# Peeling the first trip of the pipelined loops, dropping waits for zero, and loading window block numbers ten at a time on the Vector engine

A Trainium2 kernel in raw Bass, reviewed for correctness before it was run.

## The reference

~~~python
import numpy as np
import jax
import jax.numpy as jnp
def _softmax(x, axis=-1):
    return jax.nn.softmax(x, axis=axis)
def _gelu(x):
    return jax.nn.gelu(x, approximate=True)
def _silu(x):
    return jax.nn.silu(x)
def _sigmoid(x):
    return jax.nn.sigmoid(x)
def _layernorm(x, axis=-1, eps=1e-05):
    m = jnp.mean(x, axis=axis, keepdims=True)
    v = jnp.var(x, axis=axis, keepdims=True)
    return (x - m) / jnp.sqrt(v + eps)
def _scatter_add(tgt, idx, src, axis=0):
    return tgt.at[idx].add(src)
def _segment_sum(src, seg, n):
    return jax.ops.segment_sum(src, seg, n)
kernel_name = 'mk_rec_standalone_d1_rec_r8_705aee'
def setup_inputs(seed: int=0):
    np.random.seed(seed)
    _w = jnp.asarray
    def _rec_inputs():
        import jax
        import jax.numpy as jnp
        _rk = jax.random.key(seed)
        r_input = jax.random.randint(jax.random.fold_in(_rk, 1), (512, 200), 23, 149997, jnp.int32)
        return r_input
    r_input = _rec_inputs()
    def _L0_rec_setup():
        import jax, jax.numpy as jnp
        import numpy as np
        NTOKEN = 18750
        NINP = 64
        NHID = 2 * NINP
        NEDGE = 300000
        B, L = (64, 200)
        def gcn_conv(x, W, b, src, dst, n):
            h = x @ W
            deg = jnp.zeros((n,), h.dtype).at[dst].add(1.0) + 1.0
            dinv = jax.lax.rsqrt(deg)
            norm = dinv[src] * dinv[dst]
            agg = jax.ops.segment_sum(h[src] * norm[:, None], dst, num_segments=n)
            return agg + h * (dinv * dinv)[:, None] + b
        key = jax.random.key(seed)
        ks = jax.random.split(key, 8)
        def xavier(k, shape):
            scale = (2.0 / (shape[0] + shape[1])) ** 0.5
            return scale * jax.random.normal(k, shape, jnp.float32)
        emb = xavier(ks[0], (NTOKEN, NINP)).at[0].set(0.0)
        W1 = xavier(ks[1], (NINP, NHID))
        b1 = jnp.zeros((NHID,), jnp.float32)
        W2 = xavier(ks[2], (NHID, NINP))
        b2 = jnp.zeros((NINP,), jnp.float32)
        edge_index = jax.random.randint(ks[3], (2, NEDGE), 0, NTOKEN, dtype=jnp.int32).astype(jnp.int64)
        inp = jax.random.randint(ks[4], (B, L), 0, NTOKEN, dtype=jnp.int32).astype(jnp.int64)
        input_timestamp = jax.random.randint(ks[5], (B, L), 0, 37500, dtype=jnp.int32).astype(jnp.int64)
        return {'emb': emb, 'W1': W1, 'b1': b1, 'W2': W2, 'b2': b2, 'input': inp, 'input_timestamp': input_timestamp, 'edge_index': edge_index}
    _L0_rec_all = _L0_rec_setup()
    _L0_rec_in = {k: v for k, v in _L0_rec_all.items() if k in ('emb', 'W1', 'b1', 'W2', 'b2', 'input_timestamp', 'edge_index')}
    del _L0_rec_all
    return {'r_input': r_input, 'L0_rec_emb': _L0_rec_in['emb'], 'L0_rec_W1': _L0_rec_in['W1'], 'L0_rec_b1': _L0_rec_in['b1'], 'L0_rec_W2': _L0_rec_in['W2'], 'L0_rec_b2': _L0_rec_in['b2'], 'L0_rec_input_timestamp': _L0_rec_in['input_timestamp'], 'L0_rec_edge_index': _L0_rec_in['edge_index']}
def reference(r_input, L0_rec_emb, L0_rec_W1, L0_rec_b1, L0_rec_W2, L0_rec_b2, L0_rec_input_timestamp, L0_rec_edge_index):
    import jax
    import jax.numpy as jnp
    def _L0_rec_ref(emb, W1, b1, W2, b2, input, input_timestamp, edge_index):
        import jax, jax.numpy as jnp
        import numpy as np
        NTOKEN = 18750
        NINP = 64
        NHID = 2 * NINP
        NEDGE = 300000
        B, L = (64, 200)
        def gcn_conv(x, W, b, src, dst, n):
            h = x @ W
            deg = jnp.zeros((n,), h.dtype).at[dst].add(1.0) + 1.0
            dinv = jax.lax.rsqrt(deg)
            norm = dinv[src] * dinv[dst]
            agg = jax.ops.segment_sum(h[src] * norm[:, None], dst, num_segments=n)
            return agg + h * (dinv * dinv)[:, None] + b
        src, dst = (edge_index[0], edge_index[1])
        h = gcn_conv(emb, W1, b1, src, dst, NTOKEN)
        nodes = gcn_conv(h, W2, b2, src, dst, NTOKEN)
        b_, l_ = input.shape
        return nodes[input.reshape(-1)].reshape(b_, l_, NINP)
    y = _L0_rec_ref(L0_rec_emb, L0_rec_W1, L0_rec_b1, L0_rec_W2, L0_rec_b2, r_input, L0_rec_input_timestamp, L0_rec_edge_index)
    return y
_drawn_inputs = setup_inputs
def setup_inputs(seed=0):
    import zlib
    import numpy as np
    out = dict(_drawn_inputs(seed))
    spreads = {'L0_rec_b1': (0.0, 0.1), 'L0_rec_b2': (0.0, 0.1)}
    factors = {'L0_rec_emb': 8.0, 'L0_rec_W1': 8.0}
    for name, (base, spread) in spreads.items():
        noise = np.random.default_rng([zlib.crc32(name.encode()), seed]).standard_normal(out[name].shape)
        drawn = base * np.exp(spread * noise) if base else spread * noise
        out[name] = jnp.asarray(drawn.astype(out[name].dtype))
    for name, factor in factors.items():
        out[name] = (out[name] * factor).astype(out[name].dtype)
    return out
~~~

## The kernel before

This version passed the check below.

~~~python
from contextlib import ExitStack
import concourse.bass as bass
from concourse import mybir
ALU = mybir.AluOpType
ACT = mybir.ActivationFunctionType
AX = mybir.AxisListType
F32 = mybir.dt.float32
BF16 = mybir.dt.bfloat16
I32 = mybir.dt.int32
I16 = mybir.dt.int16
P = 128
NODES, F, HID, EDGES = 18750, 64, 128, 300000
BATCH, SEQ = 512, 200
REQS = BATCH * SEQ
RT = REQS // P
OG = 20
BLOCKS = -(-NODES // P)
BB = 8
NBATCH = 19
PADB = BB * NBATCH
FULLB = NODES // P
TAIL = NODES - FULLB * P
PARTS = 3
ROW = PARTS * F
CHUNKS, SB = 5, 16
COLS = (1 << SB) // P
ALL = CHUNKS * COLS
EP = 125
EC = EDGES // EP
CE = EC // CHUNKS
OFF = 2
KSHIFT = 15
PADKEY = float(2 ** 127)
TG = 20
HT = TG // 2
GROUPS = -(-(-(-EC * EP // CHUNKS // P)) * CHUNKS // TG)
TILES = GROUPS * TG
W = 2
HB = EC // TG
def gcn_program(nc, r_input, emb, w1, b1, w2, b2, edges, out):
    table = nc.dram_tensor("table", (PADB * P, ROW), BF16, kind="Internal").ap()
    nodes = nc.dram_tensor("nodes", (NODES, F), F32, kind="Internal").ap()
    ctx = ExitStack()
    with ctx:
        def sb(name, shape, dt):
            return ctx.enter_context(nc.sbuf_tensor(name, shape, dt))
        def sem(name):
            return ctx.enter_context(nc.semaphore(name))
        acc = sb("acc", [P, PADB * F], F32)
        acc3 = acc[:, :].rearrange("p (b f) -> p b f", f=F)
        raw = sb("raw", [P, 3 * EC], I32)
        dst_raw, src_raw = raw[0:EP, 0:EC], raw[0:EP, EC:2 * EC]
        dlo = raw[0:EP, 2 * EC:2 * EC + EC // 2].bitcast(BF16)
        dhi = raw[0:EP, 2 * EC + EC // 2:3 * EC].bitcast(BF16)
        skey = raw[:, 0:TILES]
        sidx = sb("sidx", [P, TILES], I32)
        sdst = raw[:, EC:EC + TILES]
        rel = raw[:, 2 * EC:2 * EC + TILES // 2].bitcast(BF16)
        sblk = raw[:, 2 * EC + EC // 2:2 * EC + EC // 2 + TILES // 2].bitcast(BF16)
        k_a = sb("k_a", [P, ALL], F32)
        k_b = sb("k_b", [P, ALL], F32)
        sgn_t = sb("sgn_t", [P, 7, P], BF16)
        sgn_l = sb("sgn_l", [P, SB - 7, COLS], BF16)
        it_i = sb("it_i", [P, COLS], I32)
        it_x = sb("it_x", [P, COLS], I32)
        it_y = sb("it_y", [P, COLS], I32)
        iorep = sb("iorep", [P, W * P, HT], BF16)
        oh = sb("oh", [P, 2, (P + BLOCKS) * HT], BF16)
        ohw = oh[:, 0, 0:W * P * HT].rearrange("p (j t) -> p j t", t=HT)
        ring = sb("ring", [P, TG, ROW], BF16)
        gidx = sb("gidx", [P, TG], I32)
        tab = sb("tab", [P, 2, BB, ROW], BF16)
        res = sb("res", [P, 2, BB * F], F32)
        stage = sb("stage", [P, BB * F], F32)
        zt = sb("zt", [P, BB * F], F32)
        tnode = sb("tnode", [P, BB * F], F32)
        blo = sb("blo", [1, TILES], I16)
        span = sb("span", [1, TILES], I16)
        gspan = sb("gspan", [1, GROUPS], I16)
        dinv = sb("dinv", [P, PADB], F32)
        deg = sb("deg", [P, PADB], F32)
        nwt = sb("nwt", [P, PADB], F32)
        colf = sb("colf", [P, P], F32)
        rowf = sb("rowf", [P, 1], F32)
        ident = sb("ident", [P, P], F32)
        sel = sb("sel", [P, 2, P], BF16)
        zero = sb("zero", [P, BLOCKS], BF16)
        zf = sb("zf", [P, P], F32)
        w1s = sb("w1s", [F, HID], F32)
        w1t = sb("w1t", [HID, P], F32)
        w2s = sb("w2s", [HID, F], F32)
        b1s = sb("b1s", [HID, 1], F32)
        b1r = sb("b1r", [HID, P], F32)
        b2r = sb("b2r", [P, F], F32)
        w12 = sb("w12", [P, P], F32)
        c12 = sb("c12", [P, F], F32)
        req = sb("req", [P, RT], I32)
        oidx = sb("oidx", [P, 2, OG], I32)
        xblk = sb("xblk", [P, PADB], F32)
        xdst = sb("xdst", [P, 1], I32)
        xdsf = sb("xdsf", [P, 1], F32)
        xoh = sb("xoh", [P, P], BF16)
        psum = [ctx.enter_context(nc.psum_tensor(f"ps{i}", [P, 512], F32)) for i in range(8)]
        emb_in = sem("emb_in")
        edge_in = sem("edge_in")
        w_in = sem("w_in")
        req_in = sem("req_in")
        iotas = sem("iotas")
        const = sem("const")
        hist_oh = sem("hist_oh")
        hist_mm = sem("hist_mm")
        step = sem("step")
        deg_ready = sem("deg_ready")
        root = sem("root")
        scaled = sem("scaled")
        part_act = sem("part_act")
        part_pool = sem("part_pool")
        tab_out = [sem(f"tab_out{s}") for s in range(2)]
        stage_done = sem("stage_done")
        k_stage = sem("k_stage")
        tr_l = sem("tr_l")
        tr_t = sem("tr_t")
        ev_l = sem("ev_l")
        ev_t = sem("ev_t")
        prep = sem("prep")
        bc = sem("bc")
        sorted_ready = sem("sorted_ready")
        idx_ready = sem("idx_ready")
        gathered = [sem(f"gathered{u}") for u in range(TG)]
        oh_ready = sem("oh_ready")
        mm_done = sem("mm_done")
        added = sem("added")
        x_oh = sem("x_oh")
        x_mm = sem("x_mm")
        x_chain = sem("x_chain")
        held = sem("held")
        setup_mm = sem("setup_mm")
        node_st = sem("node_st")
        node_tr = sem("node_tr")
        node_zt = sem("node_zt")
        node_mm = sem("node_mm")
        rows_ready = sem("rows_ready")
        nodes_out = sem("nodes_out")
        out_idx = sem("out_idx")
        got = [sem(f"got{s}") for s in range(2)]
        out_done = [sem(f"out_done{s}") for s in range(2)]
        block = ctx.enter_context(nc.Block())
        def batches(eng, body):
            with eng.Fori(0, NBATCH // 2) as i:
                for s in range(2):
                    body(i * 2 + s, s, i)
            body(NBATCH - 1, 0, NBATCH // 2)
        FREE_MM, FREE_PS = TG, 4
        NPS = 4
        phases = range(8, SB + 1)
        steps = [("sign", 0, k_b, k_a, 0)]
        turns = []
        turned = []
        done, cur, other = 1, k_a, k_b
        for k in range(1, SB + 1):
            if 1 < k < 8:
                steps.append(("sign", k - 1, cur, other, done))
                done, cur, other = done + 1, other, cur
            for bit in range(k - 1, -1, -1):
                fresh = k >= 8 and bit in (k - 1, 6)
                if fresh:
                    turns.append((done, cur))
                    cur, other = other, cur
                    steps.append(("from_l" if bit == k - 1 else "from_t", k, None, cur, 0))
                    if bit == 6:
                        turned.append(cur)
                stride = 1 << (bit - 7 if bit >= 7 else bit)
                steps.append(("exchange", stride, cur, other, 0 if fresh else done))
                done, cur, other = done + 2, other, cur
        turns.append((done, cur))
        def turn(pe, src, signal):
            for c in range(CHUNKS):
                for q in range(COLS // P):
                    mm = pe.transpose(psum[c][:, q * P:(q + 1) * P],
                                      src[:, c * COLS + q * P:c * COLS + (q + 1) * P], ident[:, :])
                mm.then_inc(signal, 1)
        class Count:
            def __init__(self, eng, name):
                self.eng, self.reg = eng, eng.alloc_register(name)
                eng.reg_mov(self.reg, 0)
            def add(self):
                self.eng.reg_add(self.reg, self.reg, 1)
            def value(self):
                return self.eng.snap(self.reg, min_val=0, max_val=1 << 24)
        @block.sync
        def _(sp):
            sp.dma_start(dst_raw, edges[1].rearrange("(p j) -> p j", p=EP)).then_inc(edge_in, 16)
            sp.dma_start(src_raw, edges[0].rearrange("(p j) -> p j", p=EP)).then_inc(edge_in, 16)
            sp.dma_start(w1s[:, :], w1).then_inc(w_in, 16)
            sp.dma_start(w2s[:, :], w2).then_inc(w_in, 16)
            sp.dma_start(b1s[:, :], b1.rearrange("(h a) -> h a", a=1)).then_inc(w_in, 16)
            sp.dma_start(b2r[:, :], b2.rearrange("(a f) -> a f", a=1).to_broadcast([P, F])).then_inc(w_in, 16)
            sp.dma_start(req[:, :], r_input.rearrange("a b -> (a b)").rearrange("(p t) -> p t", p=P)).then_inc(req_in, 16)
            sp.wait_ge(const, 1)
            sp.dma_start(acc3[:, 0:FULLB, :], emb[0:FULLB * P, :].rearrange("(b p) f -> p b f", p=P)).then_inc(emb_in, 16)
            sp.dma_start(acc3[0:TAIL, FULLB, :], emb[FULLB * P:NODES, :]).then_inc(emb_in, 16)
            for layer in range(2):
                def store(g, s, i):
                    sp.wait_ge(part_act, PARTS * (g + 1 + layer * NBATCH))
                    rows = table[bass.ds(g * (BB * P), BB * P), :].rearrange("(b p) f -> p b f", p=P)
                    sp.dma_start(rows, tab[:, s, :, :]).then_inc(tab_out[s], 16)
                batches(sp, store)
            sp.wait_ge(rows_ready, 1)
            sp.dma_start(nodes[0:FULLB * P, :].rearrange("(b p) f -> p b f", p=P), acc3[:, 0:FULLB, :]).then_inc(nodes_out, 16)
            sp.dma_start(nodes[FULLB * P:NODES, :], acc3[0:TAIL, FULLB, :]).then_inc(nodes_out, 16)
            rows = out.rearrange("a b f -> (a b) f").rearrange("(p t) f -> p (t f)", p=P)
            with sp.Fori(0, RT // OG // 2) as i:
                for s in range(2):
                    sp.wait_ge(got[s], (i + 1) * (16 * OG))
                    sp.dma_start(rows[:, bass.ds((i * 2 + s) * (OG * F), OG * F)],
                                 acc[:, s * OG * F:(s + 1) * OG * F]).then_inc(out_done[s], 16)
            for s in range(2):
                sp.wait_ge(out_done[s], 16 * (RT // OG // 2))
        @block.gpsimd
        def _(pool):
            pool.iota(it_i[:, :], pattern=[[1, COLS]], base=0, channel_multiplier=0).then_inc(iotas, 1)
            pool.iota(it_x[:, 0:P], pattern=[[1, P]], base=0, channel_multiplier=P).then_inc(iotas, 1)
            pool.iota(it_y[:, 0:1], pattern=[[1, 1]], base=0, channel_multiplier=1).then_inc(iotas, 1)
            pool.iota(iorep[:, :, :], pattern=[[1, W * P], [0, HT]], base=0, channel_multiplier=0,
                      allow_small_or_imprecise_dtypes=True).then_inc(iotas, 1)
            for layer in range(2):
                def rest(g, s, i):
                    b = g + layer * NBATCH
                    x = acc[:, bass.ds(g * (BB * F), BB * F)].rearrange("p (b f) -> p b f", f=F)
                    r = [res[:, n, :].rearrange("p (b f) -> p b f", f=F) for n in range(2)]
                    pool.wait_ge(part_act, b * PARTS + 1)
                    pool.tensor_tensor(r[0], x, tab[:, s, :, 0:F], ALU.subtract).then_inc(part_pool, 1)
                    pool.wait_ge(part_pool, b * 2 + 1)
                    pool.wait_ge(part_act, b * PARTS + 2)
                    pool.tensor_tensor(r[1], r[0], tab[:, s, :, F:2 * F], ALU.subtract).then_inc(part_pool, 1)
                batches(pool, rest)
                pool.wait_ge(tab_out[0], 16 * (NBATCH // 2 + 1) * (layer + 1))
                pool.wait_ge(tab_out[1], 16 * (NBATCH // 2) * (layer + 1))
                with pool.Fori(0, GROUPS) as i:
                    for u in range(TG):
                        if u % HT == 0:
                            pool.wait_ge(idx_ready, (i + layer * GROUPS) * 2 + (u // HT + 1))
                            pool.sem_inc(held, 1)
                        pool.indirect_dma_start(
                            out=ring[:, u, :], out_offset=None, in_=table,
                            in_offset=bass.IndirectOffsetOnAxis(ap=gidx[:, u:u + 1], axis=0)).then_inc(gathered[u], 16)
            pool.wait_ge(nodes_out, 32)
            with pool.Fori(0, RT // OG // 2) as i:
                for s in range(2):
                    pool.wait_ge(out_idx, i * 2 + (s + 1))
                    pool.wait_ge(out_done[s], i * 16)
                    pool.sem_inc(held, 1)
                    for t in range(OG):
                        pool.indirect_dma_start(
                            out=acc[:, (s * OG + t) * F:(s * OG + t + 1) * F], out_offset=None, in_=nodes,
                            in_offset=bass.IndirectOffsetOnAxis(ap=oidx[:, s, t:t + 1], axis=0)).then_inc(got[s], 16)
            for s in range(2):
                pool.wait_ge(got[s], 16 * OG * (RT // OG // 2))
        @block.scalar
        def _(act):
            act.wait_ge(deg_ready, 1)
            act.activation(nwt[:, :], deg[:, :], ACT.Sqrt).then_inc(root, 1)
            for layer in range(2):
                def parts(g, s, i):
                    b = g + layer * NBATCH
                    x = acc[:, bass.ds(g * (BB * F), BB * F)].rearrange("p (b f) -> p b f", f=F)
                    r = [res[:, n, :].rearrange("p (b f) -> p b f", f=F) for n in range(2)]
                    if layer == 0:
                        act.wait_ge(scaled, 1)
                    else:
                        act.wait_ge(node_st, 1 + g * 3 + 3)
                    if layer == 0:
                        act.wait_ge(tab_out[s], i * 16)
                    else:
                        act.wait_ge(tab_out[s], (i + (NBATCH // 2 + 1 - s)) * 16)
                    act.activation(tab[:, s, :, 0:F], x, ACT.Copy).then_inc(part_act, 1)
                    act.wait_ge(part_pool, b * 2 + 1)
                    act.activation(tab[:, s, :, F:2 * F], r[0], ACT.Copy).then_inc(part_act, 1)
                    act.wait_ge(part_pool, b * 2 + 2)
                    act.activation(tab[:, s, :, 2 * F:3 * F], r[1], ACT.Copy).then_inc(part_act, 1)
                if layer == 0:
                    batches(act, parts)
                    for n, dst in enumerate(turned):
                        for c in range(CHUNKS):
                            act.wait_ge(tr_t, n * CHUNKS + c + 1)
                            act.activation(dst[:, c * COLS:(c + 1) * COLS], psum[c][:, 0:COLS], ACT.Copy).then_inc(ev_t, 1)
                else:
                    def nodes_t(g, s, i):
                        act.wait_ge(node_tr, g + 1)
                        act.activation(zt[:, :], psum[5][:, :], ACT.Copy).then_inc(node_zt, 1)
                        parts(g, s, i)
                    batches(act, nodes_t)
                act.wait_ge(sorted_ready, 1)
                with act.Fori(0, GROUPS) as i:
                    for h in range(2):
                        act.wait_ge(mm_done, (i + layer * GROUPS) * TG + (h + 1) * HT)
                        act.copy(gidx[:, h * HT:(h + 1) * HT],
                                 sidx[:, bass.ds(i * TG + h * HT, HT)]).then_inc(idx_ready, 1)
            with act.Fori(0, RT // OG // 2) as i:
                for s in range(2):
                    act.wait_ge(got[s], i * (16 * OG))
                    act.copy(oidx[:, s, :], req[:, bass.ds((i * 2 + s) * OG, OG)]).then_inc(out_idx, 1)
        @block.tensor
        def _(pe):
            visits = Count(pe, "pe_visits")
            pe.sem_inc(mm_done, FREE_MM)
            pe.sem_inc(hist_mm, 2)
            pe.wait_ge(const, 2)
            pe.wait_ge(w_in, 64)
            pe.transpose(psum[6][:, 0:F], w1s[:, :], ident[0:F, 0:F]).then_inc(setup_mm, 1)
            pe.wait_ge(const, 3)
            pe.matmul(psum[5][:, 0:F], w1t[:, :], w2s[:, :], start=True, stop=True).then_inc(setup_mm, 1)
            pe.matmul(psum[4][:, 0:F], b1r[:, :], w2s[:, :], start=True, stop=True).then_inc(setup_mm, 1)
            pe.matmul(psum[7][:, 0:BLOCKS], sel[:, 0, :], zero[:, :], start=True, stop=False)
            with pe.Fori(0, HB) as i:
                for h in range(2):
                    lane = oh[0:EP, h, 0:P * HT].rearrange("p (j t) -> p j t", t=HT)
                    blk = oh[0:EP, h, P * HT:].rearrange("p (j t) -> p j t", t=HT)
                    pe.wait_ge(hist_oh, i * 4 + (2 * h + 2))
                    for t in range(HT):
                        mm = pe.matmul(psum[7][:, 0:BLOCKS], lane[:, :, t], blk[:, :, t], start=False, stop=False)
                    mm.then_inc(hist_mm, 1)
            pe.matmul(psum[7][:, 0:BLOCKS], sel[:, 0, :], zero[:, :], start=False, stop=True).then_inc(hist_mm, 1)
            for n, (ready, src) in enumerate(turns):
                pe.wait_ge(k_stage, ready)
                if n:
                    pe.wait_ge(ev_l if n % 2 else ev_t, (n + 1) // 2 * CHUNKS)
                turn(pe, src, tr_t if n % 2 else tr_l)
            for e in range(2):
                pe.wait_ge(prep, 1 + 5 * e)
                for c in range(CHUNKS):
                    pe.matmul(psum[c][:, 0:TILES // CHUNKS], sel[:, e, :],
                              sblk[:, c * (TILES // CHUNKS):(c + 1) * (TILES // CHUNKS)],
                              start=True, stop=True).then_inc(bc, 1)
            for layer in range(2):
                pe.wait_ge(sorted_ready, 1)
                with pe.Fori(0, GROUPS) as i:
                    most = pe.value_load(gspan[0:1, bass.ds(i, 1)], min_val=0, max_val=BLOCKS)
                    with pe.If(most >= W):
                        for u in range(TG):
                            pe.wait_ge(gathered[u], (i + (layer * GROUPS + 1)) * 16)
                        pe.sem_inc(held, 1)
                        with pe.Fori(0, TG) as u:
                            s = pe.value_load(span[0:1, bass.ds(i * TG + u, 1)], min_val=0, max_val=BLOCKS)
                            with pe.If(s >= W):
                                with pe.Fori(W, s + 1) as j:
                                    visits.add()
                                    pe.wait_ge(x_oh, visits.value())
                                    for a in range(PARTS):
                                        mm = pe.matmul(psum[4][:, 0:F], xoh[:, :],
                                                       ring[:, :, :].rearrange("p u f -> p (u f)")[:, bass.ds(u * ROW + a * F, F)],
                                                       start=(a == 0), stop=(a == PARTS - 1))
                                    mm.then_inc(x_mm, 1)
                                pe.nop()
                            pe.nop()
                        pe.nop()
                    for u in range(TG):
                        if u % HT == 0:
                            pe.wait_ge(oh_ready, (i + layer * GROUPS) * 2 + (u // HT + 1))
                        pe.wait_ge(gathered[u], (i + (layer * GROUPS + 1)) * 16)
                        pe.wait_ge(added, (i + layer * GROUPS) * TG + (u + 1))
                        for w in range(W):
                            for a in range(PARTS):
                                mm = pe.matmul(psum[u % NPS][:, w * F:(w + 1) * F],
                                               ohw[:, w * P:(w + 1) * P, u % HT], ring[:, u, a * F:(a + 1) * F],
                                               start=(a == 0), stop=(a == PARTS - 1))
                        mm.then_inc(mm_done, 1)
                if layer == 0:
                    def node_rows(g, s, i):
                        pe.wait_ge(node_st, g * 3 + 1 + 1)
                        for q in range(BB // 2):
                            mm = pe.transpose(psum[5][:, q * P:(q + 1) * P], stage[:, q * P:(q + 1) * P], ident[:, :])
                        mm.then_inc(node_tr, 1)
                        pe.wait_ge(node_zt, g + 1)
                        for q in range(BB // 2):
                            mm = pe.matmul(psum[6][:, q * P:(q + 1) * P], zt[:, q * P:(q + 1) * P], w12[:, :],
                                           start=True, stop=True)
                        mm.then_inc(node_mm, 1)
                    batches(pe, node_rows)
        @block.vector
        def _(dve):
            visits = Count(dve, "dve_visits")
            chain = Count(dve, "dve_chain")
            blk_reg = dve.alloc_register("dve_block")
            at = [0]
            def link(ins):
                at[0] += 1
                ins.then_inc(step, 1)
                dve.wait_ge(step, at[0])
            dve.sem_inc(added, FREE_PS)
            link(dve.memset(acc[:, FULLB * F:], 0.0))
            dve.sem_inc(const, 1)
            dve.memset(zero[:, :], 0.0)
            dve.memset(w12[:, :], 0.0)
            dve.memset(zf[:, :], 0.0)
            dve.memset(deg[:, :], 1.0)
            link(dve.memset(k_b[:, :], PADKEY))
            dve.wait_ge(iotas, 4)
            dve.tensor_copy(colf[:, :], it_i[:, 0:P])
            link(dve.tensor_copy(rowf[:, :], it_y[:, 0:1]))
            link(dve.tensor_scalar(ident[:, :], colf[:, :], rowf[:, 0:1], None, ALU.is_equal))
            link(dve.tensor_copy(sel[:, 0, :], ident[:, 0:1].to_broadcast([P, P])))
            link(dve.tensor_copy(sel[:, 1, :], ident[:, P - 1:P].to_broadcast([P, P])))
            link(dve.tensor_scalar(xblk[:, :], it_i[:, 0:PADB], float(P), float(OFF * P), ALU.mult, ALU.add))
            dve.sem_inc(const, 1)
            for k in range(7):
                if k == 0:
                    link(dve.tensor_scalar(k_a[:, 0:P].bitcast(I32), it_x[:, 0:P], 1, 1, ALU.logical_shift_right, ALU.bitwise_and))
                else:
                    link(dve.tensor_scalar(k_a[:, P:2 * P].bitcast(I32), it_x[:, 0:P], k, None, ALU.logical_shift_right))
                    link(dve.tensor_scalar(k_a[:, 0:P].bitcast(I32), it_x[:, 0:P], k + 1, None, ALU.logical_shift_right))
                    link(dve.tensor_tensor(k_a[:, P:2 * P].bitcast(I32), k_a[:, 0:P].bitcast(I32), k_a[:, P:2 * P].bitcast(I32), ALU.bitwise_xor))
                    link(dve.tensor_scalar(k_a[:, 0:P].bitcast(I32), k_a[:, P:2 * P].bitcast(I32), 1, None, ALU.bitwise_and))
                link(dve.tensor_scalar(sgn_t[:, k, :], k_a[:, 0:P].bitcast(I32), -2.0, 1.0, ALU.mult, ALU.add))
            for k in range(7, SB):
                x = k_a[:, 0:COLS].bitcast(I32)
                y = k_a[:, COLS:2 * COLS].bitcast(I32)
                link(dve.tensor_scalar(x, it_i[:, :], k - 7, None, ALU.logical_shift_right))
                link(dve.tensor_scalar(y, it_i[:, :], k - 6, None, ALU.logical_shift_right))
                link(dve.tensor_tensor(x, x, y, ALU.bitwise_xor))
                link(dve.tensor_scalar(y, x, 1, None, ALU.bitwise_and))
                link(dve.tensor_scalar(sgn_l[:, k - 7, :], y, -2.0, 1.0, ALU.mult, ALU.add))
            dve.wait_ge(setup_mm, 1)
            dve.wait_ge(w_in, 64)
            dve.tensor_copy(w1t[:, 0:F], psum[6][:, 0:F])
            dve.tensor_scalar(b1r[:, :], zf[:, :], b1s[:, 0:1], None, ALU.add)
            link(dve.tensor_copy(w1t[:, F:2 * F], psum[6][:, 0:F]))
            dve.sem_inc(const, 1)
            dve.wait_ge(setup_mm, 3)
            dve.tensor_copy(w12[0:F, 0:F], psum[5][0:F, 0:F])
            dve.tensor_copy(w12[F:2 * F, F:2 * F], psum[5][F:2 * F, 0:F])
            link(dve.tensor_copy(c12[:, :], psum[4][:, 0:F]))
            dve.wait_ge(req_in, 16)
            reqf, reqn = k_a[:, 0:RT], k_a[:, RT:2 * RT]
            link(dve.tensor_copy(reqf, req[:, :]))
            link(dve.tensor_scalar(reqn, reqf, 0.0, float(NODES), ALU.is_lt, ALU.mult))
            link(dve.tensor_tensor(reqf, reqf, reqn, ALU.add))
            link(dve.tensor_scalar(req[:, :], reqf, 0.0, float(NODES - 1), ALU.max, ALU.min))
            dve.wait_ge(edge_in, 32)
            low = k_a[0:EP, 0:EC].bitcast(I32)
            link(dve.tensor_scalar(low, dst_raw, P - 1, None, ALU.bitwise_and))
            link(dve.tensor_copy(dlo, low))
            link(dve.tensor_scalar(low, dst_raw, 7, None, ALU.logical_shift_right))
            link(dve.tensor_copy(dhi, low))
            with dve.Fori(0, HB) as i:
                for h in range(2):
                    lane = oh[0:EP, h, 0:P * HT].rearrange("p (j t) -> p j t", t=HT)
                    blk = oh[0:EP, h, P * HT:].rearrange("p (j t) -> p j t", t=HT)
                    dve.wait_ge(hist_mm, i * 2 + (h + 1))
                    for o, d, n in ((lane, dlo, P), (blk, dhi, BLOCKS)):
                        dve.tensor_tensor(o, iorep[0:EP, 0:n, :],
                                          d[:, bass.ds(i * TG + h * HT, HT)].unsqueeze(1).to_broadcast([EP, n, HT]),
                                          ALU.is_equal).then_inc(hist_oh, 1)
            dve.wait_ge(hist_mm, 2 + 2 * HB + 1)
            link(dve.tensor_scalar(deg[:, 0:BLOCKS], psum[7][:, 0:BLOCKS], 1.0, None, ALU.add))
            dve.sem_inc(deg_ready, 1)
            dve.wait_ge(root, 1)
            link(dve.reciprocal(dinv[:, :], nwt[:, :]))
            link(dve.tensor_tensor(nwt[:, :], dinv[:, :], dinv[:, :], ALU.mult))
            link(dve.tensor_tensor(nwt[:, :], nwt[:, :], deg[:, :], ALU.mult))
            link(dve.tensor_scalar(nwt[:, :], nwt[:, :], -0.5, 1.5, ALU.mult, ALU.add))
            link(dve.tensor_tensor(dinv[:, :], dinv[:, :], nwt[:, :], ALU.mult))
            dve.wait_ge(emb_in, 32)
            link(dve.tensor_tensor(acc3, acc3, dinv[:, :].unsqueeze(2).to_broadcast([P, PADB, F]), ALU.mult))
            dve.sem_inc(scaled, 1)
            up = k_a[0:EP, 0:EC].bitcast(I32)
            link(dve.tensor_scalar(up, dst_raw, float(OFF * P), None, ALU.add))
            link(dve.tensor_scalar(dst_raw, up, KSHIFT, None, ALU.logical_shift_left))
            link(dve.tensor_tensor(k_b[0:EP, :].bitcast(I32).rearrange("p (c j) -> p c j", j=COLS)[:, :, 0:CE],
                                   dst_raw.rearrange("p (c j) -> p c j", j=CE),
                                   src_raw.rearrange("p (c j) -> p c j", j=CE), ALU.bitwise_or))
            def signed(src, dst, k):
                a, b = (x[:, :].rearrange("p (g j) -> p g j", j=P) for x in (src, dst))
                dve.tensor_tensor(b, a, sgn_t[:, k:k + 1, :].to_broadcast([P, ALL // P, P]), ALU.mult).then_inc(k_stage, 1)
            def exchange(src, dst, stride):
                a, b = (x[:, :].rearrange("p (g t s) -> p g t s", t=2, s=stride) for x in (src, dst))
                dve.tensor_tensor(b[:, :, 0, :], a[:, :, 0, :], a[:, :, 1, :], ALU.min).then_inc(k_stage, 1)
                dve.tensor_tensor(b[:, :, 1, :], a[:, :, 0, :], a[:, :, 1, :], ALU.max).then_inc(k_stage, 1)
            for what, k, src, dst, before in steps:
                if before:
                    dve.wait_ge(k_stage, before)
                if what == "sign":
                    signed(src, dst, k)
                elif what == "exchange":
                    exchange(src, dst, k)
                elif what == "from_l":
                    for c in range(CHUNKS):
                        dve.wait_ge(tr_l, (k - 8) * CHUNKS + c + 1)
                        dve.tensor_tensor(dst[:, c * COLS:(c + 1) * COLS], psum[c][:, 0:COLS],
                                          sgn_l[:, k - 8, :], ALU.mult).then_inc(ev_l, 1)
                    dve.wait_ge(ev_l, (k - 7) * CHUNKS)
                elif what == "from_t":
                    dve.wait_ge(ev_t, (k - 7) * CHUNKS)
            rows = TILES // CHUNKS
            for c in range(CHUNKS):
                dve.wait_ge(tr_l, len(phases) * CHUNKS + c + 1)
                link(dve.tensor_copy(skey.bitcast(F32).rearrange("p (r c) -> p r c", c=CHUNKS)[:, :, c], psum[c][:, 0:rows]))
            link(dve.tensor_scalar(sidx[:, :], skey, (1 << KSHIFT) - 1, None, ALU.bitwise_and))
            link(dve.tensor_scalar(sdst, skey, KSHIFT, None, ALU.logical_shift_right))
            tmp = k_a[:, 0:TILES].bitcast(I32)
            link(dve.tensor_scalar(tmp, skey, KSHIFT + 7, None, ALU.logical_shift_right))
            link(dve.tensor_scalar(sblk, tmp, float(BLOCKS - 1 + OFF), None, ALU.min))
            dve.sem_inc(prep, 1)
            for c in range(CHUNKS):
                cut = slice(c * rows, (c + 1) * rows)
                dve.wait_ge(bc, c + 1)
                dve.tensor_scalar(blo[0:1, cut], psum[c][0:1, 0:rows], float(-OFF), None, ALU.add)
                dve.scalar_tensor_tensor(out=rel[:, cut], in0=psum[c][:, 0:rows], scalar=float(-P), in1=sdst[:, cut],
                                         op0=ALU.mult, op1=ALU.add).then_inc(prep, 1)
            dve.wait_ge(prep, 1 + CHUNKS)
            for c in range(CHUNKS):
                cut = slice(c * rows, (c + 1) * rows)
                dve.wait_ge(bc, CHUNKS + c + 1)
                link(dve.scalar_tensor_tensor(out=span[0:1, cut], in0=psum[c][0:1, 0:rows], scalar=float(-OFF),
                                              in1=blo[0:1, cut], op0=ALU.add, op1=ALU.subtract))
            link(dve.tensor_reduce(gspan[0:1, :], span[0:1, :].rearrange("p (g t) -> p g t", t=TG), AX.X, ALU.max))
            dve.sem_inc(sorted_ready, 1)
            for layer in range(2):
                base = layer * GROUPS
                with dve.Fori(0, GROUPS) as i:
                    most = dve.value_load(gspan[0:1, bass.ds(i, 1)], min_val=0, max_val=BLOCKS)
                    with dve.If(most >= W):
                        dve.wait_ge(added, (i + base) * TG + FREE_PS)
                        dve.sem_inc(held, 1)
                        with dve.Fori(0, TG) as u:
                            s = dve.value_load(span[0:1, bass.ds(i * TG + u, 1)], min_val=0, max_val=BLOCKS)
                            with dve.If(s >= W):
                                first = dve.value_load(blo[0:1, bass.ds(i * TG + u, 1)], min_val=0, max_val=BLOCKS - 1)
                                chain.add()
                                dve.tensor_scalar(xdst[:, :], skey[:, bass.ds(i * TG + u, 1)], KSHIFT, None,
                                                  ALU.logical_shift_right).then_inc(x_chain, 1)
                                dve.wait_ge(x_chain, chain.value())
                                chain.add()
                                dve.tensor_copy(xdsf[:, :], xdst[:, :]).then_inc(x_chain, 1)
                                dve.wait_ge(x_chain, chain.value())
                                dve.sem_inc(held, 1)
                                with dve.Fori(W, s + 1) as j:
                                    visits.add()
                                    dve.reg_add(blk_reg, first, j)
                                    at_blk = dve.snap(blk_reg, min_val=0, max_val=BLOCKS - 1)
                                    dve.tensor_scalar(xoh[:, :], colf[:, :], xblk[:, bass.ds(at_blk, 1)], xdsf[:, 0:1],
                                                      ALU.add, ALU.is_equal).then_inc(x_oh, 1)
                                    dve.wait_ge(x_mm, visits.value())
                                    rows_of = acc[:, bass.ds(at_blk * F, F)]
                                    chain.add()
                                    dve.tensor_tensor(rows_of, psum[4][:, 0:F], rows_of, ALU.add).then_inc(x_chain, 1)
                                    dve.wait_ge(x_chain, chain.value())
                                dve.nop()
                            dve.nop()
                        dve.nop()
                    for u in range(TG):
                        if u % HT == 0:
                            dve.tensor_tensor(ohw, iorep[:, :, :],
                                              rel[:, bass.ds(i * TG + u, HT)].unsqueeze(1).to_broadcast([P, W * P, HT]),
                                              ALU.is_equal).then_inc(oh_ready, 1)
                        first = dve.value_load(blo[0:1, bass.ds(i * TG + u, 1)], min_val=0, max_val=BLOCKS - 1)
                        dve.wait_ge(mm_done, (i + base) * TG + (u + 1 + FREE_MM))
                        dve.wait_ge(added, (i + base) * TG + (u + FREE_PS))
                        window = acc[:, bass.ds(first * F, W * F)]
                        dve.tensor_tensor(window, psum[u % NPS][:, 0:W * F], window, ALU.add).then_inc(added, 1)
                if layer == 0:
                    dve.wait_ge(added, GROUPS * TG + FREE_PS)
                    dve.sem_inc(node_st, 1)
                    def node_rows(g, s, i):
                        a3 = acc[:, bass.ds(g * (BB * F), BB * F)].rearrange("p (b f) -> p b f", f=F)
                        d3 = dinv[:, bass.ds(g * BB, BB)].unsqueeze(2).to_broadcast([P, BB, F])
                        dve.wait_ge(node_mm, g)
                        dve.tensor_tensor(stage[:, :].rearrange("p (b f) -> p b f", f=F), a3, d3, ALU.mult).then_inc(node_st, 1)
                        dve.wait_ge(node_mm, g + 1)
                        dve.tensor_tensor(tnode[:, :].rearrange("p (b f) -> p b f", f=F),
                                          psum[6][:, :].rearrange("p (b f) -> p b f", f=F),
                                          c12[:, :].unsqueeze(1).to_broadcast([P, BB, F]), ALU.add).then_inc(node_st, 1)
                        dve.wait_ge(node_st, g * 3 + 3)
                        dve.tensor_tensor(a3, tnode[:, :].rearrange("p (b f) -> p b f", f=F), d3, ALU.mult).then_inc(node_st, 1)
                    batches(dve, node_rows)
            dve.wait_ge(added, 2 * GROUPS * TG + FREE_PS)
            link(dve.tensor_tensor(acc3, acc3, dinv[:, :].unsqueeze(2).to_broadcast([P, PADB, F]), ALU.mult))
            link(dve.tensor_tensor(acc3, acc3, b2r[:, :].unsqueeze(1).to_broadcast([P, PADB, F]), ALU.add))
            dve.sem_inc(rows_ready, 1)
_INS = ["r_input", "L0_rec_emb", "L0_rec_W1", "L0_rec_b1", "L0_rec_W2", "L0_rec_b2", "L0_rec_edge_index"]
def kernel(**inputs):
    import numpy as np
    import concourse.bacc as bacc
    from concourse.bass_utils import run_bass_kernel_spmd
    nc = bacc.Bacc("TRN2", target_bir_lowering=False, num_devices=1)
    arrays, args = {}, []
    for name in _INS:
        a = np.ascontiguousarray(inputs[name])
        arrays["in_" + name] = a
        args.append(nc.dram_tensor("in_" + name, a.shape, mybir.dt.from_np(a.dtype), kind="ExternalInput").ap())
    out = nc.dram_tensor("out", (BATCH, SEQ, F), F32, kind="ExternalOutput").ap()
    gcn_program(nc, *args, out)
    r = run_bass_kernel_spmd(nc, [arrays], core_ids=[0])
    return r.results[0]["out"]
~~~

## The change

The change takes the first trip out of the batch loops and the final request loops, so a wait whose target would be zero is never issued. It also replaces the twenty single register loads per group in the Vector engine's accumulate loop with two loads of ten block numbers each. The arithmetic, buffers and semaphore protocol stay as they were, and the accumulate loop spends less sequencer time between its adds.

~~~diff
--- before.py
+++ after.py
@@ -145,9 +145,11 @@
         got = [sem(f"got{s}") for s in range(2)]
         out_done = [sem(f"out_done{s}") for s in range(2)]
         block = ctx.enter_context(nc.Block())
         def batches(eng, body):
-            with eng.Fori(0, NBATCH // 2) as i:
+            for s in range(2):
+                body(s, s, 0)
+            with eng.Fori(1, NBATCH // 2) as i:
                 for s in range(2):
                     body(i * 2 + s, s, i)
             body(NBATCH - 1, 0, NBATCH // 2)
         FREE_MM, FREE_PS = TG, 4
@@ -178,8 +180,19 @@
                 for q in range(COLS // P):
                     mm = pe.transpose(psum[c][:, q * P:(q + 1) * P],
                                       src[:, c * COLS + q * P:c * COLS + (q + 1) * P], ident[:, :])
                 mm.then_inc(signal, 1)
+        def load_row(eng, ap, most):
+            return nc.values_load_multi_w_load_instructions(
+                ap, engines=[eng.engine], min_val=0, max_val=most,
+                skip_runtime_bounds_check_because="the rows hold clamped block numbers")[1]
+        def wait_if(eng, signal, value):
+            if not (isinstance(value, int) and value == 0):
+                eng.wait_ge(signal, value)
+        def peeled(eng, n, body):
+            body(0)
+            with eng.Fori(1, n) as i:
+                body(i)
         class Count:
             def __init__(self, eng, name):
                 self.eng, self.reg = eng, eng.alloc_register(name)
                 eng.reg_mov(self.reg, 0)
@@ -208,13 +221,14 @@
             sp.wait_ge(rows_ready, 1)
             sp.dma_start(nodes[0:FULLB * P, :].rearrange("(b p) f -> p b f", p=P), acc3[:, 0:FULLB, :]).then_inc(nodes_out, 16)
             sp.dma_start(nodes[FULLB * P:NODES, :], acc3[0:TAIL, FULLB, :]).then_inc(nodes_out, 16)
             rows = out.rearrange("a b f -> (a b) f").rearrange("(p t) f -> p (t f)", p=P)
-            with sp.Fori(0, RT // OG // 2) as i:
+            def write(i):
                 for s in range(2):
                     sp.wait_ge(got[s], (i + 1) * (16 * OG))
                     sp.dma_start(rows[:, bass.ds((i * 2 + s) * (OG * F), OG * F)],
                                  acc[:, s * OG * F:(s + 1) * OG * F]).then_inc(out_done[s], 16)
+            peeled(sp, RT // OG // 2, write)
             for s in range(2):
                 sp.wait_ge(out_done[s], 16 * (RT // OG // 2))
         @block.gpsimd
         def _(pool):
@@ -244,17 +258,18 @@
                         pool.indirect_dma_start(
                             out=ring[:, u, :], out_offset=None, in_=table,
                             in_offset=bass.IndirectOffsetOnAxis(ap=gidx[:, u:u + 1], axis=0)).then_inc(gathered[u], 16)
             pool.wait_ge(nodes_out, 32)
-            with pool.Fori(0, RT // OG // 2) as i:
+            def fetch(i):
                 for s in range(2):
                     pool.wait_ge(out_idx, i * 2 + (s + 1))
-                    pool.wait_ge(out_done[s], i * 16)
+                    wait_if(pool, out_done[s], i * 16)
                     pool.sem_inc(held, 1)
                     for t in range(OG):
                         pool.indirect_dma_start(
                             out=acc[:, (s * OG + t) * F:(s * OG + t + 1) * F], out_offset=None, in_=nodes,
                             in_offset=bass.IndirectOffsetOnAxis(ap=oidx[:, s, t:t + 1], axis=0)).then_inc(got[s], 16)
+            peeled(pool, RT // OG // 2, fetch)
             for s in range(2):
                 pool.wait_ge(got[s], 16 * OG * (RT // OG // 2))
         @block.scalar
         def _(act):
@@ -269,9 +284,9 @@
                         act.wait_ge(scaled, 1)
                     else:
                         act.wait_ge(node_st, 1 + g * 3 + 3)
                     if layer == 0:
-                        act.wait_ge(tab_out[s], i * 16)
+                        wait_if(act, tab_out[s], i * 16)
                     else:
                         act.wait_ge(tab_out[s], (i + (NBATCH // 2 + 1 - s)) * 16)
                     act.activation(tab[:, s, :, 0:F], x, ACT.Copy).then_inc(part_act, 1)
                     act.wait_ge(part_pool, b * 2 + 1)
@@ -295,12 +310,13 @@
                     for h in range(2):
                         act.wait_ge(mm_done, (i + layer * GROUPS) * TG + (h + 1) * HT)
                         act.copy(gidx[:, h * HT:(h + 1) * HT],
                                  sidx[:, bass.ds(i * TG + h * HT, HT)]).then_inc(idx_ready, 1)
-            with act.Fori(0, RT // OG // 2) as i:
+            def indices(i):
                 for s in range(2):
-                    act.wait_ge(got[s], i * (16 * OG))
+                    wait_if(act, got[s], i * (16 * OG))
                     act.copy(oidx[:, s, :], req[:, bass.ds((i * 2 + s) * OG, OG)]).then_inc(out_idx, 1)
+            peeled(act, RT // OG // 2, indices)
         @block.tensor
         def _(pe):
             visits = Count(pe, "pe_visits")
             pe.sem_inc(mm_done, FREE_MM)
@@ -552,9 +568,10 @@
                         if u % HT == 0:
                             dve.tensor_tensor(ohw, iorep[:, :, :],
                                               rel[:, bass.ds(i * TG + u, HT)].unsqueeze(1).to_broadcast([P, W * P, HT]),
                                               ALU.is_equal).then_inc(oh_ready, 1)
-                        first = dve.value_load(blo[0:1, bass.ds(i * TG + u, 1)], min_val=0, max_val=BLOCKS - 1)
+                            firsts = load_row(dve, blo[0:1, bass.ds(i * TG + u, HT)], BLOCKS - 1)
+                        first = firsts[u % HT]
                         dve.wait_ge(mm_done, (i + base) * TG + (u + 1 + FREE_MM))
                         dve.wait_ge(added, (i + base) * TG + (u + FREE_PS))
                         window = acc[:, bass.ds(first * F, W * F)]
                         dve.tensor_tensor(window, psum[u % NPS][:, 0:W * F], window, ALU.add).then_inc(added, 1)
@@ -563,9 +580,9 @@
                     dve.sem_inc(node_st, 1)
                     def node_rows(g, s, i):
                         a3 = acc[:, bass.ds(g * (BB * F), BB * F)].rearrange("p (b f) -> p b f", f=F)
                         d3 = dinv[:, bass.ds(g * BB, BB)].unsqueeze(2).to_broadcast([P, BB, F])
-                        dve.wait_ge(node_mm, g)
+                        wait_if(dve, node_mm, g)
                         dve.tensor_tensor(stage[:, :].rearrange("p (b f) -> p b f", f=F), a3, d3, ALU.mult).then_inc(node_st, 1)
                         dve.wait_ge(node_mm, g + 1)
                         dve.tensor_tensor(tnode[:, :].rearrange("p (b f) -> p b f", f=F),
                                           psum[6][:, :].rearrange("p (b f) -> p b f", f=F),
~~~

## The check

The check is the build for the chip, then a run in the instruction-level simulator with its race detector on. The run must end, and the outputs must be finite and agree with the reference within bounds. The ways it can end:

A. it passes
B. a data race: two accesses to the same memory (SBUF, PSUM or DRAM) that nothing orders, a PSUM bank conflict among them
C. a semaphore race: a wait that different increments can meet, or an increment or clear that is not ordered with a wait and can change what the wait sees
D. deadlock or hang: instructions wait on each other for ever, whether the build finds the cycle, the simulator stops, or the run times out
E. NaN or inf turns up in an output or on the way
F. wrong values: finite, but they differ from the reference by more than the check allows
G. a read of memory that was never written or still holds another tile's data, or an access out of bounds
H. the build refuses the kernel: no space, an operand or instruction that the hardware rules do not allow, or a check of the builder such as low-precision accumulation
I. the chip stops the program with an error

## The review, before the run

**Batch loops.** `batches` now calls `body(0, 0, 0)` and `body(1, 1, 0)`, runs `Fori(1, 9)` over g = 2..17, then calls `body(18, 0, 9)`. That is still 19 calls with the same `(g, s, i)` triples in the same order. All five engines go through the same helper. Integer `g` and `i` already reached every body through the final call, so static `bass.ds(g * ...)` slices are not new.

**Dropped waits.** `wait_if` skips only a Python integer equal to 0, and an expression of the loop variable still waits. Skipped are `tab_out[s] >= 0` in layer 0, `node_mm >= 0`, `out_done[s] >= 0` and `got[s] >= 0`. Each was true from the start and ordered nothing.
- Layer 1 keeps `(i + (NBATCH // 2 + 1 - s)) * 16`. At i = 0 this is 160 for s = 0 and 144 for s = 1, matching the ten and nine layer-0 stores.
- The first `stage` write reads `acc` behind `dve.wait_ge(added, GROUPS * TG + FREE_PS)`, and nothing used `stage` before it.

**Request loops.** `RT // OG // 2` is 20, so `peeled` runs trip 0 and then 1..19.
- `got[s]` gains 320 per trip. `write(0)` waits for 320, and the final wait of 6400 equals 20 trips.
- `out_done[s]` ends at 320, as awaited.
- For i >= 1, `fetch` waits for `out_done[s] >= 16 * i`, so the `acc` slots it overwrites have been stored.
- `indices` waits for `got[s] >= 320 * i` before rewriting `oidx`.
- The first fetch into `acc` stays behind `nodes_out >= 32`.
- `write` closes over the outer `rows`. The `rows` inside `store` is local to that function.

**Group loop on the Vector engine.** The ten loaded values for u = 0..9 and u = 10..19 come from `blo[0:1, bass.ds(i * TG + u, HT)]`. The largest slice is 117 * 20 + 10 to 2360, which is exactly `TILES`. `firsts[u % HT]` selects element u, the same element as the old single load. `blo` is complete before `sorted_ready` and never written again, so loading early cannot return an old value. The conditional overflow path assigns its own `first`, which the main loop replaces before use.

Skipping the runtime bounds check is sound. `sblk` is clamped to 148, so `blo` is at most 146. The two-block window then ends at block 147 of 152.

**Ordering that the old loads sat between.** The loads ordered nothing that the semaphores do not.
- The `ohw` rewrite at u = 10 follows the wait at u = 9 for that tile's `mm_done`, so the Tensor engine has finished the first half. The next trip is covered by u = 19.
- Successive window adds are ordered by `added >= (i + base) * TG + (u + FREE_PS)`, which demands every earlier add.
- PSUM reuse is unchanged. The Tensor engine's wait for `added >= X + u + 1`, with four free credits, means tile u - 4 has been evacuated before its bank is written.

**Registers.** There are four row loads of ten, against forty single loads before. The number of loaded values is the same, but ten now stay live together, beside the loop index, the two counters and the wait expressions. Twenty or so live registers looks tolerable.

**Numerics.** No operation, dtype or accumulation order changes.

**Least trusted place.** `nc.values_load_multi_w_load_instructions(...)[1]` deserves the least trust. It depends on the helper accepting ten elements, accepting int16, and returning the values in position 1. Single int16 loads of this row already built and ran, the row starts are 4-byte aligned (multiples of 20 bytes), and the name suggests an (instructions, values) pair. No line of the kernel proves the last point. A mistake there would most likely be refused at the build, and less likely give wrong block numbers.

Chances: A 79%, B 3%, C 2%, D 2%, E 1%, F 3%, G 1%, H 8%, I 1%.

Forecast: A

## The result

The version passed the check.

## Which parts matter

Each of these was run through the same check:

- the change without its part at lines 273 to 303 (from `act.wait_ge(tab_out[s], i * 16)`) of the kernel before: passed the check

## Why

The change keeps every trip and every wait that can block. It moves only the first trip out of some loops, and it moves the reads of an array that no longer changes.

**Trip counts.** `batches` runs `body(s, s, 0)` for s = 0 and 1. It then runs `Fori(1, NBATCH // 2)` for g = 2 to 17, and last `body(NBATCH - 1, 0, NBATCH // 2)` for g = 18. That makes 19 calls, as before. `peeled(..., RT // OG // 2, ...)` runs trip 0 and then 1 to 19, which makes 20. Starting the inner loop at 0 would repeat trip 0, and the semaphore totals would no longer match the waits (not run).

**Dropped waits.** `if not (isinstance(value, int) and value == 0):` drops a wait only when its target is the integer 0. The comparison with 0 matters, because calls outside the loop also pass integers that are not 0. The last batch of layer 0 calls `parts` with i = 9, so the target for `tab_out[0]` is the integer 144. That wait keeps the Scalar engine from rewriting `tab[:, 0]` before the earlier stores from it have landed. A test for `int` alone would drop it and leave a race on `tab` (not run).

Layer 1 does not use the helper there. It waits for `(i + (NBATCH // 2 + 1 - s)) * 16`, which is 160 or 144 at i = 0. Those are the ten and nine stores of layer 0.

**Request loops.** After trip 0, which waits for `nodes_out`, a slot of `acc` is rewritten only after `wait_if(pool, out_done[s], i * 16)`. A slot of `oidx` is rewritten only after `wait_if(act, got[s], i * (16 * OG))`, which is 320 per trip. The next fetch into a slot needs `out_idx`, which needs those 320. So two trips never fill one `got[s]` at the same time.

The run with a part left out bears on this. With the Scalar engine's lines in their old form, its request loop runs unpeeled beside peeled loops on the Sync and GpSimd engines. In the peeled first calls of `batches` it also issues waits for 0. That version passed too, so these waits are neutral on the Scalar engine, and the loop need not have the same form on every engine.

**Row loads.** `load_row(dve, blo[0:1, bass.ds(i * TG + u, HT)], BLOCKS - 1)` stands under `if u % HT == 0`, so it starts at tiles 0 and 10 of each group. `firsts[u % HT]` is then the number of tile u. GROUPS is 118 and TILES is 2360, so the last load covers 2350 to 2359. Leaving `u` out of the slice would give the second ten tiles the block numbers of the first ten, and sums would land in wrong rows (not run).

Loading early is safe because `blo` is written only before `dve.sem_inc(sorted_ready, 1)`. Skipping the bounds check is safe because `sblk` is clamped to 148, so `blo` is at most 146, and every edge's key carries the offset `OFF * P` while pad keys are larger, so `blo` is not negative. A window then ends at block 147 of 152.

**Order of the adds.** `dve.wait_ge(added, (i + base) * TG + (u + FREE_PS))` still demands every earlier add. `dve.wait_ge(mm_done, (i + base) * TG + (u + 1 + FREE_MM))` still demands tile u's products. At u = 9 the second wait also covers the rewrite of `ohw` that follows.

**Not settled.** The row load and the peels on the other engines are present in both runs. No run isolates them, and none shows a gain in time.

## On a chip

The pass shows nothing of speed on a chip, and nothing shown says how the ten-value register load behaves there. The counting of DMA semaphores should carry over: the Trainium skill, "DMA: Bandwidth & Descriptors", says that only the full increment of 16 means the data has landed, and by the code the changed waits ask for whole multiples with no later DMA of that slot in flight.

## The review in hindsight

The forecast was right. Two steps decided it: the count of calls in `batches` and `peeled`, and the remark that the row loads "ordered nothing that the semaphores do not", which the review backed with the `mm_done` and `added` targets.

The place it trusted least, `nc.values_load_multi_w_load_instructions(...)[1]`, could not be closed from the kernel's text. The review said so and gave it a modest share of the risk. The pass shows that the build accepts ten int16 elements and that the values taken from position 1 are right enough for the outputs to agree with the reference.

One step was thin. The review says that `wait_if` "skips only a Python integer equal to 0, and an expression of the loop variable still waits". It does not work out the integer targets other than 0 that calls outside the loop pass, such as 144 for `tab_out[0]` in the last batch. The rule as stated covers them, so the conclusion stands.

## What to carry to other kernels

When a loop's first trip is peeled, list the arguments of every call, check that the trip total is unchanged, and evaluate each wait target with real integers. The reason used here for dropping a wait covers a target of 0 and no other; constant targets above 0 in calls outside the loop may still guard a buffer's reuse. When loads are hoisted and batched, check that the source is no longer written, that the last slice ends inside the array, and that the surviving semaphore waits alone order the accesses between which the loads used to stand.
